# A change to a kernel

A Trainium2 kernel in raw Bass. Each change is traced through the code before it is run; then its result is given, and at the end why.

## The inputs

From the reference program:

~~~python
kernel_name = 'mk_prb_d1_jaxref_r8_7efaf9'
~~~

The reference program's inputs, by name, type and shape:

~~~text
L0_attn_x: float32 [32, 256, 128]
L0_attn_Wq: float32 [128, 128]
L0_attn_bq: float32 [128]
L0_attn_Wk: float32 [128, 128]
L0_attn_bk: float32 [128]
L0_attn_Wv: float32 [128, 128]
L0_attn_bv: float32 [128]
L0_attn_Wo: float32 [128, 128]
L0_attn_bo: float32 [128]
L0_ffn_centroids: float32 [8, 128]
L0_ffn_Wp: float32 [128, 128]
L0_ffn_bp: float32 [128]
L0_ffn_W1: float32 [8, 128, 512]
L0_ffn_b1: float32 [8, 512]
L0_ffn_W2: float32 [8, 512, 128]
L0_ffn_b2: float32 [8, 128]
~~~

## The kernel

This version passes the check below. Parts that the changes do not touch are left out, as marked.

~~~python
import concourse.bass as bass
from concourse import mybir
from contextlib import ExitStack
import math
F32 = mybir.dt.float32
F32R = mybir.dt.float32r
BF16 = mybir.dt.bfloat16
I32 = mybir.dt.int32
U32 = mybir.dt.uint32
ALU = mybir.AluOpType
ACT = mybir.ActivationFunctionType
AX = mybir.AxisListType
P = 128
B, T, D = 32, 256, 128
H, HD = 16, 8
TOP_Q = min(int(5 * math.log(T)), T)
E, F = 8, 512
LN_EPS, EPS, MAX_NORM, MAX_SQ = 1e-5, 1e-7, 0.95, 0.99
TC = T // P
NT = B * TC
NTOK = B * T
HG = 4
NG = H // HG
SL = HG * TOP_Q
NS = H * TOP_Q
GB = P // H
QB = B // GB
FC = F // P
TILE = 256
PT_TILES = 2 * NTOK // TILE + E
LIST = PT_TILES * TILE
XW = D + 1
NOWHERE = 1 << 20
SCALE = HD ** -0.5
# ... lines 35 to 41 stand in the diff
NP = X0 + D
KEEP = X0
# ... lines 44 to 47 left out
class Chain:
    def __init__(self, eng, sem):
        self.eng, self.sem, self.n = eng, sem, 0
    def __call__(self, ins):
        self.n += 1
        ins.then_inc(self.sem, 1)
        self.eng.wait_ge(self.sem, self.n)
class Nth:
    def __init__(self, it, off, size, count):
        self.it, self.off, self.size, self.count = it, off, size, count
        self.n = it * size + off
        self.known = isinstance(it, int)
    def plus(self, m):
        return Nth(self.it, self.off + m, self.size, self.count)
# ... lines 62 to 64 left out
    def mod(self, m):
        assert self.size % m == 0
        return self.off % m
    def after(self, lag):
        return not self.known or self.n >= lag
    def upto(self, lag=0, each=1, part=None, ring=1):
        off = self.off - lag
        within = each if part is None else part + 1
        return self.it * (self.size // ring * each) + (off // ring * each + within)
    def carry(self, eng, carried):
        if not self.known:
            eng.sem_inc(carried, 1)
class Space:
    def __init__(self, nc, stack, stage):
        self.nc, self.stack, self.stage = nc, stack, stage
    def sb(self, name, shape, dt=F32):
        return self.stack.enter_context(self.nc.sbuf_tensor(f"{self.stage}_{name}", shape, dt))
    def ps(self, name, shape, dt=F32):
        return self.stack.enter_context(self.nc.psum_tensor(f"{self.stage}_{name}", shape, dt))
    def sem(self, name):
        return self.stack.enter_context(self.nc.semaphore(f"{self.stage}_{name}"))
def ds(start, size):
    return bass.ds(start, size)
def prepare(nc, k, early, a):
    with ExitStack() as stack:
        s = Space(nc, stack, "prepare")
        cent = s.sb("cent", [E, D])
        cent_sq = s.sb("cent_sq", [E, D])
# ... lines 93 to 107 left out
        loaded, consts, chain_v, chain_g = s.sem("loaded"), s.sem("consts"), s.sem("chain_v"), s.sem("chain_g")
# ... lines 109 to 111 left out
        block = stack.enter_context(nc.Block())
# ... lines 113 to 125 left out
        def _(sp):
            for dst, src in loads:
                sp.dma_start(dst, src).then_inc(loaded, 16)
            for j in range(2):
                early.load(sp, Nth(0, j, 2, B // 2))
            sp.wait_ge(loaded, 16 * len(loads))
            sp.wait_ge(parts_ready, 1)
            for j in range(3):
                sp.dma_start(k.bias3[j:j + 1, :], parts[:, j, :]).then_inc(parts_moved, 16)
            sp.wait_ge(parts_moved, 48)
        @block.gpsimd
        def _(g):
# ... lines 138 to 151 left out
            g.iota(k.tile_start[:, :], pattern=[[TILE, PT_TILES]], base=0, channel_multiplier=0,
                   allow_small_or_imprecise_dtypes=True)
            g.iota(k.token_id[:, :, :], pattern=[[P, NT], [NTOK, 2]], base=0, channel_multiplier=1)
# ... lines 155 to 161 stand in the diff
                            base=0, pattern=[[-1, P]], channel_multiplier=1)
            g.affine_select(out=k.minus_rest[:, :], in_=k.minus_rest[:, :], compare_op=ALU.is_ge, fill=0.0,
                            base=0, pattern=[[-1, P]], channel_multiplier=1)
            g.affine_select(out=k.head_mask[:, :, :, :], in_=k.head_mask[:, :, :, :], compare_op=ALU.is_ge, fill=0.0,
                            base=0, pattern=[[-HD * HG, NG], [-HD, HG], [0, TOP_Q]], channel_multiplier=1)
            chain(g.affine_select(out=k.slot_mask[:, :, :], in_=k.slot_mask[:, :, :], compare_op=ALU.is_ge, fill=0.0,
                                  base=0, pattern=[[-TOP_Q, HG], [0, HD]], channel_multiplier=1))
            g.affine_select(out=k.head_mask[:, :, :, :], in_=k.head_mask[:, :, :, :], compare_op=ALU.is_ge, fill=0.0,
                            base=HD - 1, pattern=[[HD * HG, NG], [HD, HG], [0, TOP_Q]], channel_multiplier=-1)
            g.affine_select(out=k.slot_mask[:, :, :], in_=k.slot_mask[:, :, :], compare_op=ALU.is_ge, fill=0.0,
                            base=TOP_Q - 1, pattern=[[TOP_Q, HG], [0, HD]], channel_multiplier=-1).then_inc(consts, 1)
# ... lines 173 to 214 left out
class Early:
    def __init__(self, nc, s, a):
        self.x_in = s.sb("x_in", [P, 2, 2, TC, D])
        self.x_loaded = [s.sem(f"x_loaded{i}") for i in range(2)]
        self.x_d = a["x"].rearrange("(w b) (c p) d -> p w (b c) d", p=P, b=2)
    def load(self, eng, pair):
        i = pair.mod(2)
        eng.dma_start(self.x_in[:, i, :, :, :].rearrange("p b c d -> p (b c) d"),
# ... lines 223 to 228 stand in the diff
        xn_t = s.sb("xn_t", [P, 2, T])
        stats = s.sb("stats", [P, 2, TC, 6])
        mv = s.sb("mv", [P, XR, TC, 2])
        var = s.sb("var", [P, 2, TC])
        rstd = s.sb("rstd", [P, 2, TC])
# ... lines 234 to 266 stand in the diff
                i = w.mod(2)
                if w.after(2):
# ... lines 269 to 281 stand in the diff
                i = w.mod(2)
                sp.wait_ge(xn_made, w.upto(each=2))
                sp.dma_start(xn_d[:, ds(w.n, 1), :, :].rearrange("p w c d -> p (w c) d"),
                             xn[:, 2 * i:2 * i + 2, :, :].rearrange("p b c d -> p (b c) d")).then_inc(xn_stored[i], 16)
                if w.plus(2).exists:
                    early.load(sp, w.plus(2))
                if w.after(1):
# ... lines 289 to 315 stand in the diff
                if b.plus(3).exists:
                    root(b.plus(3))
# ... lines 318 to 343 stand in the diff
                i, x = b.mod(2), b.mod(XR)
                if b.after(XR):
                    v.wait_ge(xn_stored[x // 2], pair_of(b).upto(lag=2, each=16, ring=2))
                    v.wait_ge(x_tposed, b.upto(lag=XR))
                v.wait_ge(rstd_ready, b.upto())
                for c in range(TC):
                    last = v.tensor_scalar(xn[:, x, c, :], x_in[:, x // 2, x % 2, c, :], mv[:, x, c, 0:1], rstd[:, i, c:c + 1],
                                           ALU.subtract, ALU.mult)
# ... lines 352 to 388 stand in the diff
                for c in range(TC):
# ... lines 390 to 396 stand in the diff
                i = b.mod(2)
# ... lines 398 to 409 stand in the diff
                    if w.after(2):
                        act.wait_ge(w_stored[w.mod(2)], w.upto(lag=2, each=16, ring=2))
                    act.activation(w_split[:, w.mod(2), :, 0, :], w_raw[:, w.mod(2), :, :], ACT.Copy).then_inc(w_hi_made, 1)
                act.wait_ge(projected, b.upto())
                act.activation(k.qvg[:, ds(b.n * TC, TC), :], ps_pr[i][:, :, 0:KEEP], ACT.Copy)
# ... lines 415 to 564 stand in the diff
        idx_row = s.sb("idx_row", [P, 2, NS])
        q_hi = s.sb("q_hi", [P, 2, TC, D], F32R)
        q_lo = s.sb("q_lo", [P, 2, TC, D], F32R)
        pick = s.sb("pick_slots", [P, 2, TC, NS], F32R)
# ... lines 569 to 579 left out
        at = s.sb("at", [P, 2, T])
# ... lines 581 to 591 left out
        idx_loaded, x_loaded, rows_loaded, rows_sent = ([s.sem(f"{n}{i}") for i in range(2)] for n in (
            "idx_loaded", "x_loaded", "rows_loaded", "rows_sent"))
# ... lines 594 to 600 left out
        block = stack.enter_context(nc.Block())
# ... lines 602 to 604 left out
        SIZE = 4
        turns = B // SIZE
        first, last_batch = Nth(0, 0, SIZE, B), Nth(turns - 1, SIZE - 1, SIZE, B)
        def batches(eng, step):
            for off in range(SIZE):
                step(Nth(0, off, SIZE, B))
            with eng.Fori(1, turns - 1) as it:
                for off in range(SIZE):
                    step(Nth(it, off, SIZE, B))
            for off in range(SIZE):
                step(Nth(turns - 1, off, SIZE, B))
        @block.sync
        def _(sp):
# ... lines 618 to 623 left out
            def load_idx(b):
                i = b.mod(2)
                if b.after(2):
                    sp.wait_ge(pick_made, b.upto(lag=2))
                sp.dma_start(idx_row[:, i, :], idx_d[ds(b.n, 1), :].to_broadcast([P, NS])).then_inc(idx_loaded[i], 16)
            def load_rows(b):
                i = b.mod(2)
                if b.after(2):
                    sp.wait_ge(rows_sent[i], b.upto(lag=2, each=64, ring=2))
                for j in range(2):
                    sp.dma_start(row_out[:, i, :, j, 0:D], xn_d[:, ds(b.n, 1), :, :].rearrange("p b c d -> p (b c) d")
# ... lines 635 to 640 stand in the diff
            def step(b):
                if b.plus(4).exists:
                    load_idx(b.plus(4))
                load_x(b)
                if b.plus(1).exists:
                    load_rows(b.plus(1))
            batches(sp, step)
        @block.gpsimd
        def _(g):
# ... lines 650 to 656 left out
            def scatter(b):
                i = b.mod(2)
                if b.after(2):
                    g.wait_ge(rows_sent[i], b.upto(lag=2, each=64, ring=2))
                g.tensor_copy(place_b[:, i, :, :], k.place[:, ds(b.n * 2, 2), :]).then_inc(ids_staged, 1)
                g.tensor_copy(row_out[:, i, :, :, D].bitcast(U32), k.token_id[:, ds(b.n * 2, 2), :]).then_inc(ids_staged, 1)
                g.wait_ge(rows_loaded[i], b.upto(each=32, ring=2))
                g.wait_ge(ids_staged, b.upto(each=2))
                b.carry(g, k.carried_g)
                for c in range(TC):
                    for j in range(2):
                        g.indirect_dma_start(out=k.rows_dram[:, :], in_=row_out[:, i, c, j, :], in_offset=None,
                                             out_offset=bass.IndirectOffsetOnAxis(ap=place_b[:, i, c, j:j + 1], axis=0)
# ... lines 670 to 675 stand in the diff
                scatter(b)
            batches(g, step)
            for i in range(2):
                g.wait_ge(rows_sent[i], 64 * (B // 2))
        @block.vector
        def _(v):
            def select(b, c):
                i = b.mod(2)
                if c == 0:
                    v.wait_ge(idx_loaded[i], b.upto(each=16, ring=2))
# ... lines 686 to 761 left out
            def step(b):
                if b.plus(1).exists:
                    maxes(b.plus(1))
                if b.plus(-2).exists:
                    base(b.plus(-2))
                if b.plus(2).exists:
                    mask_q(b.plus(2))
                normalise(b)
# ... lines 770 to 912 left out
def experts(nc, k, a):
    RING = 6
# ... lines 915 to 943 left out
        block = stack.enter_context(nc.Block())
        rows_d = k.rows_dram[:, :].rearrange("(t h p) c -> p t h c", h=2, p=P)
        w_d = k.w_dram[:, :].rearrange("(e p) m -> p e m", p=P)
# ... lines 947 to 955 left out
        first = Nth(0, 0, RING, PT_TILES)
        last_tile = Nth(PT_TILES // RING - 1, RING - 1, RING, PT_TILES)
# ... lines 958 to 985 left out
            def step(j):
                r = j.mod(RING)
                g.wait_ge(y_copied, j.upto())
                j.carry(g, k.carried_g)
                for h_ in range(2):
                    g.indirect_dma_start(out=k.y_dram[:, :], out_offset=bass.IndirectOffsetOnAxis(ap=dest[:, r, h_:h_ + 1], axis=0),
                                         in_=y_rows[:, r, h_, :], in_offset=None,
                                         bounds_check=bound, oob_is_err=False).then_inc(scattered[r], 16)
# ... lines 994 to 1043 left out
            def step(j):
                up(j)
                if j.plus(1).exists:
                    turn_in(j.plus(1))
                if j.plus(-1).exists:
                    down(j.plus(-1))
                if j.plus(-2).exists:
                    turn_out(j.plus(-2))
# ... lines 1052 to 1118 left out
            def step(j):
                if j.plus(1).exists:
                    x_split(j.plus(1))
                if j.plus(-1).exists:
                    y_add(j.plus(-1))
                h_low(j)
                if j.plus(-2).exists:
                    y_copy(j.plus(-2))
# ... lines 1127 to 1150 left out
        block = stack.enter_context(nc.Block())
# ... lines 1152 to 1160 left out
        def _(sp):
            def step(b):
                i = b.mod(YR)
                if b.after(YR):
                    sp.wait_ge(added, b.upto(lag=YR))
                for j in range(2):
                    sp.dma_start(y[:, i, j, :, :], y_d[:, j, ds(b.n * N, N), :]).then_inc(loaded[i], 16)
            each_step(sp, step)
# ... lines 1169 to 1206 left out
class Kept:
    def __init__(self, nc, s):
# ... lines 1209 to 1214 left out
        self.ident = s.sb("ident", [P, P])
        self.minus_rest = s.sb("minus_rest", [P, P], BF16)
        self.ones_bf = s.sb("ones_bf", [P, P], BF16)
        self.head_mask = s.sb("head_mask", [P, NG, HG, TOP_Q])
        self.slot_mask = s.sb("slot_mask", [SL, HG, HD])
        self.expert_id = s.sb("expert_id", [P, E])
        self.tile_start = s.sb("tile_start", [1, PT_TILES])
        self.token_id = s.sb("token_id", [P, NT, 2], I32)
# ... lines 1223 to 1236 stand in the diff
        self.arg = s.sb("arg", [P, 2, NT])
# ... lines 1238 to 1248 stand in the diff
        self.rows_dram = nc.dram_tensor("rows_scratch", (LIST, XW), F32).ap()
        self.w_dram = nc.dram_tensor("w_scratch", (E * P, WM), F32).ap()
        self.idx_dram = nc.dram_tensor("idx_scratch", (B * H, TOP_Q), F32).ap()
    def q_of(self, b):
        return self.qvg[:, ds(b.n * TC, TC), 0:D]
    def own(self, sel):
        return sel[:, :].rearrange("p (g w) -> p g w", w=P + 32)[:, :, 0:32]
def program(nc, a, out):
    with ExitStack() as stack:
        k = Kept(nc, Space(nc, stack, "kept"))
        with ExitStack() as inner:
# ... lines 1260 to 1266 stand in the diff
_INS = ["L0_attn_x", "L0_attn_Wq", "L0_attn_bq", "L0_attn_Wk", "L0_attn_bk", "L0_attn_Wv", "L0_attn_bv", "L0_attn_Wo",
        "L0_attn_bo", "L0_ffn_centroids", "L0_ffn_Wp", "L0_ffn_bp", "L0_ffn_W1", "L0_ffn_b1", "L0_ffn_W2", "L0_ffn_b2"]
# ... lines 1269 to 1277 left out
        args[name.split("_")[-1]] = nc.dram_tensor(f"in_{name}", x.shape, mybir.dt.from_np(x.dtype), kind="ExternalInput").ap()
# ... lines 1279 to 1282 left out
~~~

## The check

Each version is built for the chip and then run in the instruction-level simulator with its race detector on. The run must end, and the outputs must be finite and agree with the reference within bounds. A version can fail by a data race, a semaphore race, a deadlock, NaN or inf, wrong values, a read of memory that it has not written, or a refusal by the build. The simulator fills memory that was never written with NaN and refuses most reads of bytes that still belong to an earlier tile. The race detector takes semaphore waits and drains, with what follows from them, as order. Queue order serves between TensorE's matmuls and transposes, except in the row-tile case below; on another engine it does not order a compute instruction's write after an earlier compute instruction's read, whatever the distance. It also counts as data races, when nothing orders them, two engines on one PSUM bank and 32-partition quadrant, reads included; two matmuls from different row tiles of one tiling mode into one bank and quadrant; and two Pool instructions in which different Q7 cores both read or both write the same 16 partitions, the cores being counted from each operand's start partition. A wait on an engine's compute instruction covers its earlier compute instructions. Most reads of SBUF or PSUM bytes last written under another tensor's name are refused, padding included.

## Change 1, to the kernel above

~~~diff
--- before.py
+++ after.py
@@ -35,7 +35,6 @@
 BC = 8
 WM = 4 * F + BC
 WSLOTS = 3
-INIT = 9
 BIG = 1e30
 G0 = 2 * D
 X0 = G0 + E
@@ -155,7 +154,7 @@
             g.iota(k.token_in_batch[:, :], pattern=[[P, TC]], base=0, channel_multiplier=1,
                    allow_small_or_imprecise_dtypes=True)
             g.memset(k.unused[:, :, 0:D], 0.0)
-            chain(g.iota(k.unused[:, :, D].bitcast(I32), pattern=[[0, INIT]], base=NOWHERE, channel_multiplier=0))
+            chain(g.iota(k.unused[:, :, D].bitcast(I32), pattern=[[0, 2]], base=NOWHERE, channel_multiplier=0))
             g.tensor_copy(k.token_row[:, :], ramp_i[:, :])
             g.tensor_scalar(k.causal_ramp[:, :], ramp_i[:, :], -BIG, None, ALU.mult)
             g.affine_select(out=k.ident[:, :], in_=k.ident[:, :], compare_op=ALU.not_equal, fill=1.0,
@@ -223,6 +222,8 @@
                       self.x_d[:, ds(pair.n, 1), :, :].rearrange("p w c d -> p (w c) d")).then_inc(self.x_loaded[i], 16)
 def project(nc, k, early, a):
     XR = 4
+    GN = NT // QB
+    RANKS, DISTS, CHOICES = 11, 14, 15
     with ExitStack() as stack:
         s = Space(nc, stack, "project")
         xn = s.sb("xn", [P, XR, TC, D])
@@ -234,33 +235,75 @@
         sq = s.sb("sq", [P, 2, TC, D])
         w_raw = s.sb("w_raw", [P, 2, 2, 2 * P])
         w_split = s.sb("w_split", [P, 2, 2, 2, 2 * P], F32R)
-        ps_xt = [s.ps(f"ps_xt{i}", [P, T]) for i in range(2)]
+        q_norm = s.sb("q_norm", [P, TC, B, H])
+        norm_sq = s.sb("norm_sq", [P, NT])
+        qn_t = s.sb("qn_t", [P, 2, T])
+        top8 = s.sb("top8", [P, 8])
+        idx_u = s.sb("idx_u", [P, QB, 32], U32)
+        idx_f = s.sb("idx_f", [P, QB, TOP_Q])
+        idx_rows = s.sb("idx_rows", [P, SL])
+        n2 = s.sb("n2", [P, GN])
+        xs = s.sb("xs", [P, GN])
+        xs2 = s.sb("xs2", [P, GN])
+        xsq = s.sb("xsq", [P, GN])
+        omx = s.sb("omx", [P, GN])
+        omc = s.sb("omc", [P, E])
+        prod = s.sb("prod", [P, GN, E])
+        diff = s.sb("diff", [P, 2, GN, E])
+        denom = s.sb("denom", [P, 2, GN, E])
+        dist = s.sb("dist", [P, GN, E])
+        code = s.sb("code", [P, GN, E])
+        best = s.sb("best", [P, GN])
+        a_plus = s.sb("a_plus", [P, 2, NT])
+        pick = s.sb("pick", [P, 2, NT])
+        hot = s.sb("hot", [P, 2, NT, E])
+        both = s.sb("both", [P, NT, E], BF16)
+        spot = s.sb("spot", [P, NT, E])
+        own_spot = s.sb("own_spot", [P, 2, NT, E])
+        run = s.sb("run", [P, E, NT])
+        zero64 = s.sb("zero64", [P, NT])
+        total = s.sb("total", [P, E])
+        tiles_i = s.sb("tiles_i", [P, E], I32)
+        tiles_f = s.sb("tiles_f", [P, E])
+        ends = s.sb("ends", [P, E])
+        ps_xt = s.ps("ps_xt", [P, 2, T])
         ps_pr = [s.ps(f"ps_pr{i}", [P, TC, 512]) for i in range(2)]
         ps_k = [s.ps(f"ps_k{i}", [P, T]) for i in range(2)]
+        ps_late = s.ps("ps_late", [P, 512])
+        ps_qn, ps_idx = ps_late[:, 0:T], ps_late[:, T:T + P]
+        ps_rank, ps_cnt = ps_pr[0][:, 0, :], ps_pr[0][:, 1, :]
         xn_stored, w_loaded, w_stored = ([s.sem(f"{n}{i}") for i in range(2)] for n in ("xn_stored", "w_loaded", "w_stored"))
         (bias_stored, w_hi_made, w_made, stats_made, aggregated, var_ready, rstd_ready, xn_made, x_tposed, xt_copied,
          projected, kept) = (s.sem(n) for n in (
             "bias_stored", "w_hi_made", "w_made", "stats_made", "aggregated", "var_ready", "rstd_ready", "xn_made",
             "x_tposed", "xt_copied", "projected", "kept"))
+        (summed, qn_tposed, qn_copied, topped, idx_stored, idx_loaded, idx_tposed, measured, chosen, both_ready, ranked,
+         place_links) = (s.sem(n) for n in (
+            "summed", "qn_tposed", "qn_copied", "topped", "idx_stored", "idx_loaded", "idx_tposed", "measured", "chosen",
+            "both_ready", "ranked", "place_links"))
         block = stack.enter_context(nc.Block())
         x_in, x_loaded = early.x_in, early.x_loaded
         xn_d = k.xn_dram[:, :].rearrange("(w c p) d -> p w c d", p=P, c=2 * TC)
         w1_d = a["W1"].rearrange("e d (u c f) -> d e u c f", u=2, c=2)
         w2_d = a["W2"].rearrange("e (u c f) d -> f e u c d", u=2, c=2)
         ws_d = k.w_dram[:, 0:4 * F].rearrange("(e p) (q u f) -> p e q u f", p=P, q=4, u=2)
+        idx_of = k.idx_dram[:, :].rearrange("(g p) r -> p g r", p=P)
+        idx_quads = k.idx_dram[:, :].rearrange("(n j) r -> n (j r)", j=HG)
         assert B // 2 == E * 2 and FC == 4
-        turns = B // XR
-        first, last_batch = Nth(0, 0, XR, B), Nth(turns - 1, XR - 1, XR, B)
+        first, last_batch = Nth(0, 0, B, B), Nth(0, B - 1, B, B)
         def pair_of(b):
-            return Nth(b.it, b.off // 2, 2, B // 2)
-        def batches(eng, step):
-            for off in range(XR):
-                step(Nth(0, off, XR, B))
-            with eng.Fori(1, turns - 1) as it:
-                for off in range(XR):
-                    step(Nth(it, off, XR, B))
-            for off in range(XR):
-                step(Nth(turns - 1, off, XR, B))
+            return Nth(0, b.off // 2, B // 2, B // 2)
+        def batches(step):
+            for off in range(B):
+                step(Nth(0, off, B, B))
+        def phase(b, lag):
+            return (b.n - lag) // GB, (b.n - lag) % GB
+        def own(g):
+            return slice(g * GN, (g + 1) * GN)
+        def over_experts(ap, n=GN):
+            return ap.unsqueeze(2).to_broadcast([P, n, E])
+        def over_tokens(ap, n=GN):
+            return ap.unsqueeze(1).to_broadcast([P, n, E])
         @block.sync
         def _(sp):
             def load_w(w):
@@ -269,13 +312,18 @@
                     sp.wait_ge(w_made, w.upto(lag=2))
                 for n, w_d in enumerate((w1_d, w2_d)):
                     sp.dma_start(w_raw[:, i, n, :].rearrange("p (c f) -> p c f", c=2),
-                                 w_d[:, ds(w.it + w.off // 2, 1), w.mod(2), :, :].rearrange("p e c f -> p (e c) f")
-                                 ).then_inc(w_loaded[i], 16)
+                                 w_d[:, w.off // 2, w.mod(2), :, :]).then_inc(w_loaded[i], 16)
             def store_w(w):
                 i = w.mod(2)
                 sp.wait_ge(w_made, w.upto())
-                sp.dma_start(ws_d[:, ds(w.it + w.off // 2, 1), :, w.mod(2), :].rearrange("p e q f -> p (e q) f"),
+                sp.dma_start(ws_d[:, w.off // 2, :, w.mod(2), :],
                              w_split[:, i, :, :, :].rearrange("p n a m -> p (n a) m").bitcast(F32)).then_inc(w_stored[i], 16)
+            def store_idx(g):
+                sp.wait_ge(topped, (g + 1) * (RANKS + 1))
+                sp.dma_start(idx_of[:, g, :], idx_f[:, g, :]).then_inc(idx_stored, 16)
+            def load_idx(g):
+                sp.wait_ge(idx_stored, 16 * (g + 1))
+                sp.dma_start(idx_rows[g * 32:(g + 1) * 32, :], idx_quads[g * 32:(g + 1) * 32, :]).then_inc(idx_loaded, 16)
             sp.dma_start(k.w_dram[:, 4 * F:WM].rearrange("(e p) m -> p e m", p=P), k.expert_bias[:, :, :]).then_inc(bias_stored, 16)
             load_w(pair_of(first))
             def step(w):
@@ -289,27 +337,59 @@
                     store_w(w.plus(-1))
                 if w.plus(1).exists:
                     load_w(w.plus(1))
-            for off in range(2):
-                step(Nth(0, off, 2, B // 2))
-            with sp.Fori(1, turns - 1) as it:
-                for off in range(2):
-                    step(Nth(it, off, 2, B // 2))
-            for off in range(2):
-                step(Nth(turns - 1, off, 2, B // 2))
+                g, at = w.n // 4 - 2, w.n % 4
+                if g >= 0 and at == 2:
+                    store_idx(g)
+                if g >= 0 and at == 3:
+                    load_idx(g)
+            for off in range(B // 2):
+                step(Nth(0, off, B // 2, B // 2))
             store_w(pair_of(last_batch))
+            sp.dma_start(k.rows_dram[2 * NTOK:LIST, :].rearrange("(t p h) c -> p t (h c)", p=P, h=2),
+                         k.unused[:, :, :].rearrange("p h c -> p (h c)").unsqueeze(1).to_broadcast([P, E, 2 * XW])
+                         ).then_inc(k.rows_inited, 16)
+            store_idx(2)
+            load_idx(2)
+            store_idx(3)
+            load_idx(3)
+            sp.wait_ge(idx_loaded, 64)
             sp.wait_ge(bias_stored, 16)
             for i in range(2):
                 sp.wait_ge(xn_stored[i], 16 * (B // 4))
                 sp.wait_ge(w_stored[i], 16 * (B // 4))
         @block.gpsimd
-        def _(g):
+        def _(g_):
             def root(b):
                 i = b.mod(2)
-                g.wait_ge(var_ready, b.upto())
-                b.carry(g, k.carried_g)
-                if b.after(2):
-                    g.wait_ge(xn_made, b.upto(lag=2))
-                g.tensor_tensor(rstd[:, i, :], var[:, i, :], k.pow_mhalf[:, 0:TC], ALU.pow).then_inc(rstd_ready, 1)
+                g_.wait_ge(var_ready, b.upto())
+                if b.after(2):
+                    g_.wait_ge(xn_made, b.upto(lag=2))
+                g_.tensor_tensor(rstd[:, i, :], var[:, i, :], k.pow_mhalf[:, 0:TC], ALU.pow).then_inc(rstd_ready, 1)
+            link = Chain(g_, measured)
+            def ball(g):
+                norms = norm_sq[:, own(g)]
+                g_.wait_ge(kept, (g + 1) * GB)
+                link(g_.tensor_scalar(n2[:, :], norms, EPS * EPS, None, ALU.max))
+                link(g_.tensor_tensor(xs[:, :], n2[:, :], k.pow_mhalf[:, 0:GN], ALU.pow))
+                link(g_.tensor_scalar(xs[:, :], xs[:, :], MAX_NORM, 1.0, ALU.mult, ALU.min))
+                link(g_.tensor_tensor(xsq[:, :], xs[:, :], xs[:, :], ALU.mult))
+                link(g_.tensor_tensor(xsq[:, :], xsq[:, :], norms, ALU.mult))
+            def gaps(g):
+                i = g % 2
+                if g >= 2:
+                    g_.wait_ge(chosen, (g - 1) * CHOICES)
+                link(g_.tensor_scalar(xsq[:, :], xsq[:, :], MAX_SQ, None, ALU.min))
+                link(g_.tensor_scalar(xs2[:, :], xs[:, :], -2.0, None, ALU.mult))
+                link(g_.tensor_tensor(prod[:, :, :], k.qvg[:, own(g), G0:X0], over_experts(xs2[:, :]), ALU.mult))
+                link(g_.tensor_tensor(diff[:, i, :, :], over_experts(xsq[:, :]), over_tokens(k.cent_sq[:, :]), ALU.add))
+            def denoms(g):
+                i = g % 2
+                link(g_.tensor_tensor(diff[:, i, :, :], diff[:, i, :, :], prod[:, :, :], ALU.add))
+                link(g_.tensor_scalar(diff[:, i, :, :], diff[:, i, :, :], 0.0, 2.0, ALU.max, ALU.mult))
+                link(g_.tensor_scalar(omx[:, :], xsq[:, :], -1.0, 1.0, ALU.mult, ALU.add))
+                link(g_.tensor_tensor(denom[:, i, :, :], over_experts(omx[:, :]), over_tokens(omc[:, :]), ALU.mult))
+                link(g_.tensor_scalar(denom[:, i, :, :], denom[:, i, :, :], EPS, None, ALU.add))
+            link(g_.tensor_scalar(omc[:, :], k.cent_sq[:, :], -1.0, 1.0, ALU.mult, ALU.add))
             for j in range(3):
                 root(first.plus(j))
             def step(b):
@@ -318,26 +398,35 @@
                 if b.mod(2) == 0:
                     w = pair_of(b)
                     i = w.mod(2)
-                    g.wait_ge(w_hi_made, w.upto())
-                    w.carry(g, k.carried_g)
+                    g_.wait_ge(w_hi_made, w.upto())
                     if w.after(2):
-                        g.wait_ge(w_stored[i], w.upto(lag=2, each=16, ring=2))
-                    g.tensor_tensor(w_split[:, i, :, 1, :], w_raw[:, i, :, :], w_split[:, i, :, 0, :].bitcast(F32), ALU.subtract
-                                    ).then_inc(w_made, 1)
-            batches(g, step)
+                        g_.wait_ge(w_stored[i], w.upto(lag=2, each=16, ring=2))
+                    g_.tensor_tensor(w_split[:, i, :, 1, :], w_raw[:, i, :, :], w_split[:, i, :, 0, :].bitcast(F32), ALU.subtract
+                                     ).then_inc(w_made, 1)
+                g, at = phase(b, 9)
+                if g >= 0 and at == 0:
+                    ball(g)
+                if g >= 0 and at == 1:
+                    gaps(g)
+                    denoms(g)
+            batches(step)
+            ball(QB - 1)
+            gaps(QB - 1)
+            denoms(QB - 1)
         @block.vector
         def _(v):
-            def moments(b):
+            def moments(b, between, after):
                 i, x = b.mod(2), b.mod(XR)
                 v.wait_ge(x_loaded[x // 2], pair_of(b).upto(each=16, ring=2))
                 for c in range(TC):
                     last = v.bn_stats(stats[:, i, c, :], x_in[:, x // 2, x % 2, c, :])
                 last.then_inc(stats_made, 1)
+                between()
                 v.wait_ge(stats_made, b.upto())
-                b.carry(v, k.carried_v)
                 for c in range(TC):
                     last = v.bn_aggr(mv[:, x, c, :], stats[:, i, c, :])
                 last.then_inc(aggregated, 1)
+                after()
                 v.wait_ge(aggregated, b.upto())
                 v.tensor_scalar(var[:, i, :], mv[:, x, :, 1], LN_EPS, None, ALU.add).then_inc(var_ready, 1)
             def norm(b):
@@ -352,37 +441,149 @@
                 last.then_inc(xn_made, 1)
             def sums(b):
                 v.wait_ge(kept, b.upto())
-                v.tensor_reduce(k.q_norm[:, :, ds(b.n, 1), :].rearrange("p c b h -> p (c b) h"),
-                                k.q_of(b).rearrange("p c (h d) -> p c h d", d=HD), AX.X, ALU.add, apply_absolute_value=True)
-            moments(first)
+                v.tensor_reduce(q_norm[:, :, ds(b.n, 1), :].rearrange("p c b h -> p (c b) h"),
+                                k.q_of(b).rearrange("p c (h d) -> p c h d", d=HD), AX.X, ALU.add, apply_absolute_value=True
+                                ).then_inc(summed, 1)
+            def rank(g, n):
+                i, r = g % 2, n // 3 * 8
+                if n == 0:
+                    v.wait_ge(qn_copied, g + 1)
+                if g + n:
+                    v.wait_ge(topped, g * (RANKS + 1) + n)
+                if n % 3 == 0:
+                    v.max(top8[:, :], qn_t[:, i, :]).then_inc(topped, 1)
+                elif n % 3 == 1:
+                    v.max_index(idx_u[:, g, r:r + 8], top8[:, :], qn_t[:, i, :]).then_inc(topped, 1)
+                else:
+                    v.match_replace(qn_t[:, i, :], top8[:, :], qn_t[:, i, :], -1.0).then_inc(topped, 1)
+                if n == RANKS - 1:
+                    v.wait_ge(topped, g * (RANKS + 1) + RANKS)
+                    v.tensor_copy(idx_f[:, g, :], idx_u[:, g, 0:TOP_Q]).then_inc(topped, 1)
+            def choose(g, n):
+                i, sl = g % 2, own(g)
+                m = (n - 3) % 6
+                j = (n - 3) // 6
+                if n == 0:
+                    v.wait_ge(measured, 1 + DISTS * (g + 1))
+                if g + n:
+                    v.wait_ge(chosen, g * CHOICES + n)
+                if n == 0:
+                    last = v.reciprocal(denom[:, i, :, :], denom[:, i, :, :])
+                elif n == 1:
+                    last = v.tensor_tensor(dist[:, :, :], denom[:, i, :, :], diff[:, i, :, :], ALU.mult)
+                elif n == 2:
+                    last = v.tensor_scalar(dist[:, :, :], dist[:, :, :], 1.0, 1.0 + EPS, ALU.add, ALU.max)
+                elif n == CHOICES - 1:
+                    last = v.tensor_tensor(both[:, sl, :], hot[:, 0, sl, :], hot[:, 1, sl, :], ALU.add)
+                elif m == 0:
+                    last = v.tensor_reduce(k.arg[:, j, sl], dist[:, :, :], AX.X, ALU.min)
+                elif m == 1:
+                    last = v.tensor_tensor(code[:, :, :], dist[:, :, :], over_experts(k.arg[:, j, sl]), ALU.is_equal)
+                elif m == 2:
+                    last = v.scalar_tensor_tensor(code[:, :, :], code[:, :, :], -float(E), over_tokens(k.expert_id[:, :]),
+                                                  ALU.mult, ALU.add)
+                elif m == 3:
+                    last = v.tensor_reduce(best[:, :], code[:, :, :], AX.X, ALU.min)
+                elif m == 4:
+                    last = v.tensor_tensor(hot[:, j, sl, :], code[:, :, :], over_experts(best[:, :]), ALU.is_equal)
+                else:
+                    last = v.scalar_tensor_tensor(dist[:, :, :], hot[:, 0, sl, :], BIG, dist[:, :, :], ALU.mult, ALU.add)
+                last.then_inc(chosen, 1)
+            def nothing():
+                pass
+            moments(first, nothing, nothing)
             for j in range(2):
-                moments(first.plus(j + 1))
+                moments(first.plus(j + 1), nothing, nothing)
                 norm(first.plus(j))
             def step(b):
+                g, at = phase(b, 11)
+                busy = g >= 0 and at < 5
+                def rank_two():
+                    rank(g, 2 * at)
+                    rank(g, 2 * at + 1)
+                def choose_one():
+                    choose(g, 3 * at)
                 if b.plus(2).exists:
                     norm(b.plus(2))
                 if b.plus(3).exists:
-                    moments(b.plus(3))
+                    moments(b.plus(3), choose_one if busy else nothing, rank_two if busy else nothing)
+                elif busy:
+                    choose_one()
+                    rank_two()
+                if busy:
+                    choose(g, 3 * at + 1)
                 if b.plus(-2).exists:
                     sums(b.plus(-2))
-            batches(v, step)
+                if busy:
+                    choose(g, 3 * at + 2)
+                    if at == 4:
+                        rank(g, RANKS - 1)
+            batches(step)
             sums(last_batch.plus(-1))
             sums(last_batch)
+            v.memset(zero64[:, :], 0.0)
+            for n in range(RANKS):
+                rank(QB - 1, n)
+            for n in range(CHOICES):
+                choose(QB - 1, n)
+            v.wait_ge(chosen, QB * CHOICES).then_inc(both_ready, 1)
+            v.tensor_scalar(k.rad[:, :, :], k.arg[:, :, :], -1.0, None, ALU.add)
+            chain = Chain(v, place_links)
+            chain(v.tensor_scalar(a_plus[:, :, :], k.arg[:, :, :], 1.0, None, ALU.add))
+            v.tensor_tensor(k.rad[:, :, :], k.rad[:, :, :], a_plus[:, :, :], ALU.mult)
+            v.wait_ge(ranked, 1)
+            counts = ps_cnt.rearrange("p (n e) -> p e n", e=E)
+            chain(v.tensor_reduce(total[:, :], counts, AX.X, ALU.add))
+            chain(v.tensor_scalar(tiles_i[:, :], total[:, :], float(TILE - 1), None, ALU.add))
+            chain(v.tensor_scalar(tiles_i[:, :], tiles_i[:, :], int(math.log2(TILE)), int(math.log2(TILE)),
+                                  ALU.arith_shift_right, ALU.logical_shift_left))
+            chain(v.tensor_copy(tiles_f[:, :], tiles_i[:, :]))
+            chain(v.tensor_tensor_scan(ends[:, :], tiles_f[:, :], zero64[:, 0:E], 0.0, ALU.add, ALU.add))
+            chain(v.tensor_tensor(k.starts[:, :], ends[:, :], tiles_f[:, :], ALU.subtract))
+            v.tensor_scalar(k.last_tile[:, :], ends[0:1, :], 1.0 / TILE, -1.0, ALU.mult, ALU.add)
+            for e in range(E):
+                last = v.tensor_tensor_scan(run[:, e, :], counts[:, e, :], zero64[:, :], k.starts[:, e:e + 1], ALU.add, ALU.add)
+            chain(last)
+            v.tensor_scalar(k.last_tile[:, :], k.last_tile[:, :], 0, None, ALU.max)
+            chain(v.tensor_tensor(spot[:, :, :], run[:, :, :].rearrange("p e n -> p n e"),
+                                  ps_rank.rearrange("p (n e) -> p n e", e=E), ALU.add))
+            for j in range(2):
+                last = v.tensor_tensor(own_spot[:, j, :, :], spot[:, :, :], hot[:, j, :, :], ALU.mult)
+            chain(last)
+            for j in range(2):
+                last = v.tensor_reduce(pick[:, j, :], own_spot[:, j, :, :], AX.X, ALU.add)
+            chain(last)
+            v.tensor_copy(k.place[:, :, :], pick[:, :, :].rearrange("p s n -> p n s"))
+            v.wait_ge(idx_tposed, 1)
+            chain(v.tensor_copy(k.idx_col[:, :], ps_idx[0:SL, :]))
+            v.tensor_scalar(k.minus_idx[:, :], k.idx_col[:, :], -1.0, None, ALU.mult)
+            v.tensor_scalar(k.causal_off[:, :], k.idx_col[:, :], 0.5, BIG, ALU.add, ALU.mult)
         @block.tensor
         def _(pe):
             def turn(b):
                 i = b.mod(2)
                 pe.wait_ge(xn_made, b.upto())
-                if b.after(2):
-                    pe.wait_ge(xt_copied, b.upto(lag=2))
+                if b.after(1):
+                    pe.wait_ge(xt_copied, b.upto(lag=1))
                 for c in range(TC):
-                    last = pe.transpose(ps_xt[i][:, c * P:(c + 1) * P], xn[:, b.mod(XR), c, :], k.ident[:, :])
+                    last = pe.transpose(ps_xt[:, i, c * P:(c + 1) * P], xn[:, b.mod(XR), c, :], k.ident[:, :])
                 last.then_inc(x_tposed, 1)
+            def turn_sums(g):
+                pe.wait_ge(summed, (g + 1) * GB)
+                if g:
+                    pe.wait_ge(qn_copied, g)
+                for c in range(TC):
+                    last = pe.transpose(ps_qn[:, c * P:(c + 1) * P],
+                                        q_norm[:, c, g * GB:(g + 1) * GB, :].rearrange("p b h -> p (b h)"), k.ident[:, :])
+                last.then_inc(qn_tposed, 1)
             turn(first)
             def step(b):
                 i = b.mod(2)
                 if b.plus(1).exists:
                     turn(b.plus(1))
+                g, at = phase(b, 10)
+                if g >= 0 and at == 0:
+                    turn_sums(g)
                 pe.wait_ge(xt_copied, b.upto())
                 if b.after(2):
                     pe.wait_ge(kept, b.upto(lag=2))
@@ -390,7 +591,15 @@
                     pe.matmul(ps_pr[i][:, c, 0:NP], k.ones_bf[0:3, :], k.bias3[:, 0:NP], start=True, stop=False)
                     pe.matmul(ps_pr[i][:, c, 0:NP], xn_t[:, i, c * P:(c + 1) * P], k.w_proj[:, :], start=False, stop=True)
                 pe.matmul(ps_k[i][:, :], k.wk[:, :], xn_t[:, i, :], start=True, stop=True).then_inc(projected, 1)
-            batches(pe, step)
+            batches(step)
+            turn_sums(QB - 1)
+            pe.wait_ge(both_ready, 1)
+            pe.wait_ge(kept, B)
+            pair_mask = both[:, :, :].rearrange("p n e -> p (n e)")
+            pe.matmul(ps_rank, k.minus_rest[:, :], pair_mask, start=True, stop=True)
+            pe.matmul(ps_cnt, k.ones_bf[:, :], pair_mask, start=True, stop=True).then_inc(ranked, 1)
+            pe.wait_ge(idx_loaded, 16 * QB)
+            pe.transpose(ps_idx[0:SL, :], idx_rows[:, :], k.ident[:, :]).then_inc(idx_tposed, 1)
         @block.scalar
         def _(act):
             def copy_xt(b):
@@ -398,12 +607,20 @@
                 act.wait_ge(x_tposed, b.upto())
                 if b.after(2):
                     act.wait_ge(projected, b.upto(lag=2))
-                act.activation(xn_t[:, i, :], ps_xt[i][:, :], ACT.Copy).then_inc(xt_copied, 1)
+                act.activation(xn_t[:, i, :], ps_xt[:, i, :], ACT.Copy).then_inc(xt_copied, 1)
+            def copy_sums(g):
+                act.wait_ge(qn_tposed, g + 1)
+                if g >= 2:
+                    act.wait_ge(topped, (g - 1) * (RANKS + 1))
+                act.activation(qn_t[:, g % 2, :], ps_qn, ACT.Copy).then_inc(qn_copied, 1)
             copy_xt(first)
             def step(b):
                 i = b.mod(2)
                 if b.plus(1).exists:
                     copy_xt(b.plus(1))
+                g, at = phase(b, 10)
+                if g >= 0 and at == 0:
+                    copy_sums(g)
                 if i == 0:
                     w = pair_of(b)
                     act.wait_ge(w_loaded[w.mod(2)], w.upto(each=32, ring=2))
@@ -415,150 +632,10 @@
                 act.activation(k.k_t[:, ds(b.n * T, T)], ps_k[i][:, :], ACT.Identity, bias=k.b_cols[:, 0:1])
                 for c in range(TC):
                     last = act.activation(sq[:, i, c, :], ps_pr[i][:, c, X0:NP], ACT.Square,
-                                          accum_out=k.norm_sq[:, ds(b.n * TC + c, 1)])
+                                          accum_out=norm_sq[:, ds(b.n * TC + c, 1)])
                 last.then_inc(kept, 1)
-            batches(act, step)
-def route(nc, k):
-    with ExitStack() as stack:
-        s = Space(nc, stack, "route")
-        qn_t = s.sb("qn_t", [P, QB, T])
-        top8 = s.sb("top8", [P, QB, 8])
-        idx_u = s.sb("idx_u", [P, QB, 32], U32)
-        idx_f = s.sb("idx_f", [P, QB, TOP_Q])
-        idx_rows = s.sb("idx_rows", [P, SL])
-        n2 = s.sb("n2", [P, NT])
-        xs = s.sb("xs", [P, NT])
-        xsq = s.sb("xsq", [P, NT])
-        omx = s.sb("omx", [P, NT])
-        omc = s.sb("omc", [P, E])
-        t1 = s.sb("t1", [P, NT, E])
-        t2 = s.sb("t2", [P, NT, E])
-        dist = s.sb("dist", [P, NT, E])
-        a_plus = s.sb("a_plus", [P, 2, NT])
-        pick = s.sb("pick", [P, 2, NT])
-        hot = s.sb("hot", [P, 2, NT, E])
-        both = s.sb("both", [P, NT, E], BF16)
-        run = s.sb("run", [P, E, NT])
-        zero64 = s.sb("zero64", [P, NT])
-        tiles_i = s.sb("tiles_i", [P, E], I32)
-        tiles_f = s.sb("tiles_f", [P, E])
-        ends = s.sb("ends", [P, E])
-        ps_qn = s.ps("ps_qn", [P, QB, T])
-        ps_idx = s.ps("ps_idx", [P, P])
-        ps_rank = s.ps("ps_rank", [P, NT * E])
-        ps_cnt = s.ps("ps_cnt", [P, NT * E])
-        total = s.sb("total", [P, E])
-        rows_inited, qn_tposed, qn_copied, idx_made, idx_stored, idx_loaded, idx_tposed, chain_v = (s.sem(n) for n in (
-            "rows_inited", "qn_tposed", "qn_copied", "idx_made", "idx_stored", "idx_loaded", "idx_tposed", "chain_v"))
-        n2_ready, xs_ready, both_ready, ranked = (s.sem(n) for n in ("n2_ready", "xs_ready", "both_ready", "ranked"))
-        block = stack.enter_context(nc.Block())
-        rows_d = k.rows_dram[:, :].rearrange("(t p n) c -> p t (n c)", p=P, n=INIT)
-        shares = LIST // P // INIT
-        @block.sync
-        def _(sp):
-            for t in range(shares):
-                sp.dma_start(rows_d[:, t, :], k.unused[:, :, :].rearrange("p n c -> p (n c)")).then_inc(rows_inited, 16)
-            sp.wait_ge(idx_made, 1)
-            sp.dma_start(k.idx_dram[:, :].rearrange("(g p) r -> p g r", p=P), idx_f[:, :, :]).then_inc(idx_stored, 16)
-            sp.wait_ge(idx_stored, 16)
-            sp.dma_start(idx_rows[:, :], k.idx_dram[:, :].rearrange("(n j) r -> n (j r)", j=HG)).then_inc(idx_loaded, 16)
-            sp.wait_ge(idx_loaded, 16)
-            sp.wait_ge(rows_inited, 16 * shares)
-        @block.tensor
-        def _(pe):
-            for g in range(QB):
-                for c in range(TC):
-                    last = pe.transpose(ps_qn[:, g, c * P:(c + 1) * P],
-                                        k.q_norm[:, c, g * GB:(g + 1) * GB, :].rearrange("p b h -> p (b h)"), k.ident[:, :])
-            last.then_inc(qn_tposed, 1)
-            pe.wait_ge(both_ready, 1)
-            pair_mask = both[:, :, :].rearrange("p n e -> p (n e)")
-            pe.matmul(ps_rank[:, :], k.minus_rest[:, :], pair_mask, start=True, stop=True)
-            pe.matmul(ps_cnt[:, :], k.ones_bf[:, :], pair_mask, start=True, stop=True).then_inc(ranked, 1)
-            pe.wait_ge(idx_loaded, 16)
-            pe.transpose(ps_idx[0:SL, :], idx_rows[:, :], k.ident[:, :]).then_inc(idx_tposed, 1)
-        @block.scalar
-        def _(act):
-            act.wait_ge(qn_tposed, 1)
-            act.activation(qn_t[:, :, :], ps_qn[:, :, :], ACT.Copy).then_inc(qn_copied, 1)
-        @block.gpsimd
-        def _(g):
-            g.wait_ge(n2_ready, 1)
-            g.tensor_tensor(xs[:, :], n2[:, :], k.pow_mhalf[:, 0:NT], ALU.pow).then_inc(xs_ready, 1)
-        @block.vector
-        def _(v):
-            chain = Chain(v, chain_v)
-            dots = k.qvg[:, :, G0:X0]
-            def over_experts(ap):
-                return ap.unsqueeze(2).to_broadcast([P, NT, E])
-            def over_tokens(ap):
-                return ap.unsqueeze(1).to_broadcast([P, NT, E])
-            v.tensor_scalar(n2[:, :], k.norm_sq[:, :], EPS * EPS, None, ALU.max).then_inc(n2_ready, 1)
-            v.wait_ge(qn_copied, 1)
-            for r in range(0, TOP_Q, 8):
-                for g in range(QB):
-                    last = v.max(top8[:, g, :], qn_t[:, g, :])
-                chain(last)
-                for g in range(QB):
-                    last = v.max_index(idx_u[:, g, r:r + 8], top8[:, g, :], qn_t[:, g, :])
-                chain(last)
-                if r + 8 < TOP_Q:
-                    for g in range(QB):
-                        last = v.match_replace(qn_t[:, g, :], top8[:, g, :], qn_t[:, g, :], -1.0)
-                    chain(last)
-            v.tensor_copy(idx_f[:, :, :], idx_u[:, :, 0:TOP_Q]).then_inc(idx_made, 1)
-            v.wait_ge(xs_ready, 1)
-            chain(v.tensor_scalar(xs[:, :], xs[:, :], MAX_NORM, 1.0, ALU.mult, ALU.min))
-            chain(v.tensor_tensor(xsq[:, :], xs[:, :], xs[:, :], ALU.mult))
-            chain(v.tensor_tensor(xsq[:, :], xsq[:, :], k.norm_sq[:, :], ALU.mult))
-            chain(v.tensor_scalar(xsq[:, :], xsq[:, :], MAX_SQ, None, ALU.min))
-            v.tensor_scalar(omx[:, :], xsq[:, :], -1.0, 1.0, ALU.mult, ALU.add)
-            v.tensor_scalar(omc[:, :], k.cent_sq[:, :], -1.0, 1.0, ALU.mult, ALU.add)
-            v.tensor_tensor(t2[:, :, :], over_experts(xsq[:, :]), over_tokens(k.cent_sq[:, :]), ALU.add)
-            chain(v.tensor_tensor(t1[:, :, :], dots, over_experts(xs[:, :]), ALU.mult))
-            chain(v.scalar_tensor_tensor(t2[:, :, :], t1[:, :, :], -2.0, t2[:, :, :], ALU.mult, ALU.add))
-            v.tensor_scalar(t2[:, :, :], t2[:, :, :], 0.0, 2.0, ALU.max, ALU.mult)
-            chain(v.tensor_tensor(t1[:, :, :], over_experts(omx[:, :]), over_tokens(omc[:, :]), ALU.mult))
-            chain(v.tensor_scalar(t1[:, :, :], t1[:, :, :], EPS, None, ALU.add))
-            chain(v.reciprocal(t1[:, :, :], t1[:, :, :]))
-            chain(v.tensor_tensor(t1[:, :, :], t1[:, :, :], t2[:, :, :], ALU.mult))
-            chain(v.tensor_scalar(dist[:, :, :], t1[:, :, :], 1.0, 1.0 + EPS, ALU.add, ALU.max))
-            for j in range(2):
-                chain(v.tensor_reduce(k.arg[:, j, :], dist[:, :, :], AX.X, ALU.min))
-                chain(v.tensor_tensor(t2[:, :, :], dist[:, :, :], over_experts(k.arg[:, j, :]), ALU.is_equal))
-                chain(v.scalar_tensor_tensor(t2[:, :, :], t2[:, :, :], -float(E), over_tokens(k.expert_id[:, :]), ALU.mult, ALU.add))
-                chain(v.tensor_reduce(pick[:, j, :], t2[:, :, :], AX.X, ALU.min))
-                chain(v.tensor_tensor(hot[:, j, :, :], t2[:, :, :], over_experts(pick[:, j, :]), ALU.is_equal))
-                if j == 0:
-                    chain(v.scalar_tensor_tensor(dist[:, :, :], hot[:, 0, :, :], BIG, dist[:, :, :], ALU.mult, ALU.add))
-            v.tensor_tensor(both[:, :, :], hot[:, 0, :, :], hot[:, 1, :, :], ALU.add).then_inc(both_ready, 1)
-            v.tensor_scalar(k.rad[:, :, :], k.arg[:, :, :], -1.0, None, ALU.add)
-            v.memset(zero64[:, :], 0.0)
-            chain(v.tensor_scalar(a_plus[:, :, :], k.arg[:, :, :], 1.0, None, ALU.add))
-            v.tensor_tensor(k.rad[:, :, :], k.rad[:, :, :], a_plus[:, :, :], ALU.mult)
-            v.wait_ge(ranked, 1)
-            counts = ps_cnt[:, :].rearrange("p (n e) -> p e n", e=E)
-            chain(v.tensor_reduce(total[:, :], counts, AX.X, ALU.add))
-            chain(v.tensor_scalar(tiles_i[:, :], total[:, :], float(TILE - 1), None, ALU.add))
-            chain(v.tensor_scalar(tiles_i[:, :], tiles_i[:, :], int(math.log2(TILE)), int(math.log2(TILE)),
-                                  ALU.arith_shift_right, ALU.logical_shift_left))
-            chain(v.tensor_copy(tiles_f[:, :], tiles_i[:, :]))
-            chain(v.tensor_tensor_scan(ends[:, :], tiles_f[:, :], zero64[:, 0:E], 0.0, ALU.add, ALU.add))
-            chain(v.tensor_tensor(k.starts[:, :], ends[:, :], tiles_f[:, :], ALU.subtract))
-            for e in range(E):
-                last = v.tensor_tensor_scan(run[:, e, :], counts[:, e, :], zero64[:, :], k.starts[:, e:e + 1], ALU.add, ALU.add)
-            chain(last)
-            chain(v.tensor_tensor(t1[:, :, :],
-                                  run[:, :, :].rearrange("p e n -> p n e"),
-                                  ps_rank[:, :].rearrange("p (n e) -> p n e", e=E), ALU.add))
-            for j in range(2):
-                chain(v.tensor_tensor(t2[:, :, :], t1[:, :, :], hot[:, j, :, :], ALU.mult))
-                chain(v.tensor_reduce(pick[:, j, :], t2[:, :, :], AX.X, ALU.add))
-            v.tensor_copy(k.place[:, :, :], pick[:, :, :].rearrange("p s n -> p n s"))
-            v.wait_ge(idx_tposed, 1)
-            chain(v.tensor_copy(k.idx_col[:, :], ps_idx[0:SL, :]))
-            v.tensor_scalar(k.minus_idx[:, :], k.idx_col[:, :], -1.0, None, ALU.mult)
-            v.tensor_scalar(k.causal_off[:, :], k.idx_col[:, :], 0.5, BIG, ALU.add, ALU.mult)
+            batches(step)
+            copy_sums(QB - 1)
 def attend(nc, k, a):
     with ExitStack() as stack:
         s = Space(nc, stack, "attend")
@@ -635,6 +712,11 @@
                                  ).then_inc(rows_loaded[i], 16)
             load_idx(first)
             load_idx(first.plus(1))
+            rows_t = k.rows_dram[:, :].rearrange("(t p h) c -> t p (h c)", p=P, h=2)
+            for e in range(E):
+                t = sp.value_load(k.last_tile[:, e:e + 1], min_val=0, max_val=PT_TILES - 1)
+                sp.dma_start(rows_t[ds(t, 1), :, :].rearrange("t p c -> (t p) c"),
+                             k.unused[:, :, :].rearrange("p h c -> p (h c)")).then_inc(k.rows_inited, 16)
             load_rows(first)
             load_idx(first.plus(2))
             load_idx(first.plus(3))
@@ -670,6 +752,7 @@
                                              ).then_inc(rows_sent[i], 16)
             for j in range(3):
                 low_half(first.plus(j))
+            g.wait_ge(k.rows_inited, 16 * (E + 1))
             def step(b):
                 if b.plus(3).exists:
                     low_half(b.plus(3))
@@ -1223,14 +1306,12 @@
         self.token_in_batch = s.sb("token_in_batch", [P, TC])
         self.token_row = s.sb("token_row", [P, T])
         self.causal_ramp = s.sb("causal_ramp", [P, T])
-        self.unused = s.sb("unused", [P, INIT, XW])
+        self.unused = s.sb("unused", [P, 2, XW])
         self.pow_mhalf = s.sb("pow_mhalf", [P, NT])
         self.pow_half = s.sb("pow_half", [P, 2 * NT])
         self.cent_sq = s.sb("cent_sq", [P, E])
         self.qvg = s.sb("qvg", [P, NT, KEEP])
         self.k_t = s.sb("k_t", [P, B * T])
-        self.q_norm = s.sb("q_norm", [P, TC, B, H])
-        self.norm_sq = s.sb("norm_sq", [P, NT])
         self.place = s.sb("place", [P, NT, 2], U32)
         self.tile_expert = s.sb("tile_expert", [1, PT_TILES + WSLOTS], I32)
         self.pair_weight = s.sb("pair_weight", [P, 2, NT])
@@ -1238,11 +1319,13 @@
         self.rad = s.sb("rad", [P, 2, NT])
         self.root = s.sb("root", [P, 2, NT])
         self.starts = s.sb("starts", [P, E])
+        self.last_tile = s.sb("last_tile", [1, E], I32)
         self.idx_col = s.sb("idx_col", [SL, P])
         self.minus_idx = s.sb("minus_idx", [SL, P])
         self.causal_off = s.sb("causal_off", [SL, P])
         self.sel_hi = s.sb("sel_hi", [SL, NG * (P + 32)], F32R)
         self.sel_lo = s.sb("sel_lo", [SL, NG * (P + 32)], F32R)
+        self.rows_inited = s.sem("rows_inited")
         self.carried_v, self.carried_g, self.carried_s = s.sem("carried_v"), s.sem("carried_g"), s.sem("carried_s")
         self.xn_dram = nc.dram_tensor("xn_scratch", (NTOK, D), F32).ap()
         self.y_dram = nc.dram_tensor("y_scratch", (2 * NTOK, D), F32).ap()
@@ -1260,7 +1343,6 @@
             early = Early(nc, Space(nc, inner, "early"), a)
             prepare(nc, k, early, a)
             project(nc, k, early, a)
-        route(nc, k)
         attend(nc, k, a)
         experts(nc, k, a)
         combine(nc, k, out)
~~~

### Trace

**Step 1. The hunks.**
- Constants: `INIT` goes. The iota on `k.unused` covers 2 rows, and `k.unused` becomes [128, 2, 129].
- `project` tensors and semaphores: gains the routing tensors and 12 semaphores. `ps_xt` becomes one tensor, and `ps_late` is new. `ps_rank` and `ps_cnt` alias `ps_pr[0]`.
- `project` loops: unrolled over 32 batches, with W indices turned into plain ints.
- Sync: `store_idx`, `load_idx`, and one DMA into `k.rows_dram[2 * NTOK:LIST, :]` on `k.rows_inited`.
- Pool: `ball`, `gaps`, `denoms` on `measured`.
- Vector: `rank` (`topped`), `choose` (`chosen`), a routing tail, `k.last_tile`.
- PE and ACT: `turn_sums`, `copy_sums`, rank and count matmuls, index transpose.
- `route` is removed, along with its `sp.wait_ge(rows_inited, 16 * shares)`.
- `attend`: eight register-addressed DMAs into `rows_dram`, and a Pool wait for `16 * (E + 1)`.
- `Kept`: `q_norm` and `norm_sq` leave; `last_tile` and `rows_inited` enter.

**Step 2. Constants.** TOP_Q = int(27.7) = 27, so there are rounds at r = 0, 8, 16, 24. Four max, four max_index and three match_replace make 11 = `RANKS`; the copy makes 12 per group. `choose` runs n = 0..2, 3..8 (j=0), 9..13 (j=1) and 14, which is 15 = `CHOICES`. Pool links are 5 + 4 + 5 = 14 = `DISTS`, plus one for `omc`, which matches `1 + DISTS * (g + 1)`.

**Step 3. PSUM.** `ps_xt` takes 2048 bytes, one bank; `ps_pr` four; `ps_k` at most two; `ps_late` one. Eight fit. Can PE write one half of `ps_xt` while ACT reads the other? `turn(b)` now waits `xt_copied` at `b.upto(lag=1)` = b, so the copy of b-1 is over. For b=1 the wait is 1, for b=31 it is 31. In `ps_late`, `turn_sums(g)` waits `qn_copied` ≥ g. The index transpose waits `idx_loaded` 64, which follows `topped` 48 and so `qn_copied` 4. The rank and count matmuls wait `kept` ≥ 32, after ACT's last reads of `ps_pr`. No conflict of bank and quadrant remains.

**Step 4. Group schedule and deadlock.** Group g covers b = 8g..8g+7. Vector's `sums(8g+7)` comes in its step 8g+9. PE's `turn_sums(g)` and ACT's `copy_sums(g)` come in step 8g+10, and `rank(g, 0)` in step 8g+11. Pool does `ball(g)` in step 8g+9 and `gaps`, `denoms` in 8g+10; `choose(g, 0)` is in Vector step 8g+11. For g=0: `ball` waits `kept` 8, which ACT gives in step 7, fed by roots Pool issued by step 5. For the middle group g=1: steps 17 to 19 behave the same. For g=2, b=29..31 has no `moments`, and `elif busy` runs the work. g=3 follows all loops, after `sums(31)`. Sync at w=10 waits `topped` 12 (Vector step 15, whose pair 9 was loaded at w=7). At w=14 it waits 24 (Vector step 23). No cycle appears.

**Step 5. Reuse of the new buffers.** `qn_t[:, g % 2]` is rewritten after `topped` ≥ 12(g-1): 12 for g=2. `diff` and `denom` are rewritten by `gaps(g)` and `denoms(g)` after `chosen` ≥ 15(g-1). `top8`, `dist`, `code` and `best` sit behind waits on every previous count. Pool's `xs`, `xsq`, `prod` and `omx` are linked one at a time, which also answers the Trainium skill's warning that consecutive Pool instructions are no barrier between cores. `both_ready` is raised after `chosen` 60, so `both` is complete.

**Step 6. Index traffic.** `store_idx(g)` writes rows 128g..128g+127. `load_idx(g)` reads quads 32g..32g+31, the same rows. At each `idx_stored` wait (16, 32, 48, 64) exactly that many increments have been issued, so no later DMA can fill the count. W slices: `w_d[:, e, u]` is [128, 2, 128] into [128, 2, 128]; `ws_d[:, e, :, u, :]` is [128, 4, 256], matching `w_split`.

**Step 7. Tail of Vector.** `ends`, `starts`, `run`, `spot`, `own_spot` and `pick` are separated by `chain`. `last_tile` is written before `chain(last)` and read by the max afterwards. Scans take at most one PSUM tensor each. `zero64` is set long before its first reader, with `topped` waits between. These close.

**Step 8. Rows initialisation: values.** Every expert's padding lies in its last tile. Tiles beyond all experts are ≥ 64, since 16384 pairs fill at least 64 tiles of 256. The static DMA covers rows 16384..18431, tiles 64..71. The dynamic DMAs cover tiles `ends[e]/256 - 1`. Pool waits 144 before any scatter, so scatters follow all nine. Values hold.

**Step 9. Rows initialisation: order among the nine writes.** Do they touch the same rows? With e=7, `ends[7]/256` is the sum of rounded-up tile counts: at least 64, and above 64 unless every expert's count is a multiple of 256. About half a tile of padding per expert gives some 68, so t = 67 and rows 67·256.. lie inside the static DMA's range. What orders them? The static DMA ends in `.then_inc(k.rows_inited, 16)`. Sync then waits `topped`, `idx_stored`, `idx_loaded` 64, `bias_stored`, `xn_stored` and `w_stored`; none is `rows_inited`. The old wait on it left with `route`. In `attend` Sync does `value_load` and `sp.dma_start(rows_t[ds(t, 1), ...` without waiting either. The only wait is Pool's `16 * (E + 1)`, after all nine. The name `k.rows_inited` is new, so unprinted unchanged lines cannot wait on it.

**Step 10. Could another rule order them?** Both are SP DMAs. The Trainium skill on DMA says data descriptors carry no barrier and that one queue does not order two DMAs; only the completion semaphore does. The later `idx_loaded` completion therefore does not stand for the static DMA. The block boundary's instructions are not printed; a drain of Sync is not the completion of its DMAs. Both DMAs write identical bytes, so values survive, but two unordered writes to one DRAM tile remain. An expert without tokens would add a second overlap among the dynamic eight.

**Step 11. Weighing.** Space grows by about 25 KiB in `project`, far from the limit. No deadlock or wrong value was found. The forecast is a data race on `rows_dram`: the static fill of tiles 64..71 against the last experts' tile fills. The remaining doubt is whether the detector orders DMAs of one queue or at the block's end.

Verdict before the run: it fails with a data race (chance of passing: 36 in 100).

### Result

The version passed the check. It also gave the right result on a Trainium2 chip.

## Why change 1 passed

A near version failed with a semaphore race:

~~~text
SemaphoreRace: SP (I-312) waits for semaphore $140 project_idx_stored >= 48, which can be met by SP (I-308) (incremented it to 48) and also by SP (I-310) (incremented it to 64): on hardware the wait may pass after either.
~~~

From that version to this one:

~~~diff
--- before.py
+++ after.py
@@ -350,6 +350,6 @@
                          ).then_inc(k.rows_inited, 16)
             store_idx(2)
+            load_idx(2)
             store_idx(3)
-            load_idx(2)
             load_idx(3)
             sp.wait_ge(idx_loaded, 64)
~~~

The tightest place is the one counter `idx_stored`, shared by four stores. `load_idx(g)` waits `16 * (g + 1)`, which proves store g only if every later store's increments are ordered after that wait or after the increments it counts. The tail issues `store_idx(2)`, `load_idx(2)`, `store_idx(3)`, `load_idx(3)`, so at the wait for 48 only three stores exist. The near version issued `store_idx(3)` before `load_idx(2)`. Its message says the wait `>= 48` can be met by I-308 and also by I-310. The message gives the rule; the Trainium skill on DMA gives its cause: engines finish independently, so a later DMA's early increments fill the count.

The fill of `rows_dram[2 * NTOK:LIST, :]` and the register-addressed fills share no wait on `rows_inited` before Pool's 144. Sync does pass `sp.wait_ge(idx_loaded, 64)`, and `load_idx(3)` was issued after the static fill. This is the likely order. On the chip, the DMA page's strongly ordered increment follows every earlier write of its engine; slowest dims of 128 and 32 partitions give k = 16 for both. No message tests this pair.

The trace in hindsight. Step 10 went wrong: "The later `idx_loaded` completion therefore does not stand for the static DMA." It took the missing barrier between data descriptors and left out the same page's strongly ordered increment. Comparing k would have settled it: 128 partitions and 32 partitions both use all 16 engines, and all four loads must reach 64. The page's counterexample needs a later DMA with smaller k.

Step 9 rightly found the overlapping tiles, but "none is `rows_inited`" does not make them unordered. Step 10's extra overlap, an expert without tokens, would let two register-addressed fills write one tile of equal bytes; the passing version still has that, and it is not run as far as the printed text shows. Step 6 closed the `idx_stored` risk correctly.

To carry over. When several DMAs add to one semaphore, check at each wait that every later increment is ordered after the wait or after the increments it counts. Before calling two DMAs of one queue unordered, look for a full-count wait on a DMA issued after the first on that queue and compare how many engines each uses.
